# A change to a kernel

A Trainium2 kernel in raw Bass. Each change is traced through the code before it is run; then its result is given, and at the end why.

## The inputs

From the reference program:

~~~python
kernel_name = 'mk_adj_resnorm_d4_adj_r2_6f4469'
~~~

The reference program's inputs, by name, type and shape:

~~~text
x: float32 [8, 1024, 128]
adj: int32 [8, 1024, 1024]
L0_gnn_W: float32 [256, 128]
L0_gnn_b: float32 [128]
L1_gnn_W: float32 [128, 128]
L1_gnn_b: float32 [128]
L1_gnn_a: float32 [256]
L2_gnn_W: float32 [128, 128]
L2_gnn_a: float32 [256, 1]
L3_gnn_att_W: float32 [128, 128]
L3_gnn_W0: float32 [128, 128]
L3_gnn_b0: float32 [128]
L3_gnn_W1: float32 [128, 128]
L3_gnn_b1: float32 [128]
~~~

## The kernel

This version passes the check below. Parts that the changes do not touch are left out, as marked.

~~~python
import concourse.bass as bass
from concourse import mybir
from contextlib import ExitStack
F32 = mybir.dt.float32
BF16 = mybir.dt.bfloat16
F32R = mybir.dt.float32r
I32 = mybir.dt.int32
U32 = mybir.dt.uint32
ALU = mybir.AluOpType
ACT = mybir.ActivationFunctionType
AX = mybir.AxisListType
P = 128
SAMPLES = 25
NEG_SLOPE = 0.2
EPS = 1e-5
GROUP = 4
PARTS = 3
HALF = 4
RING = 3
LOWEST = -3.0e38
MASKED = 1000.0
GATHERED = (18, 17)
GATHERED_FIRST = 12
LATE = 6
PAUSE = 256
PAUSED = 1
PICKED = (SAMPLES - GATHERED[0], SAMPLES - GATHERED[1])
PICKS = PICKED[0] + PICKED[1]
MADE_BY = ("AA", "DA", "AA", "AA", "DD", "DA", "AA", "DD", "DA", "DD", "DD", "AA", "DD", "AA", "DD")
BESIDE = (1, 5, 8, 14)
PICKED_FIRST = SAMPLES - GATHERED_FIRST
FIRST_SHARE = 5
X_PARTS = 2
CHUNKS = 2
RSQRT_GUESS = float(0x5f3759df)
THIRD = 0.375 ** 0.5
class Signal:
    def __init__(self, ctx, nc, name, per, unit=1, ahead=0, first=None):
        self.sem = ctx.enter_context(nc.semaphore(name))
        self.per, self.unit, self.ahead = per, unit, ahead
        self.extra = 0 if first is None else first - per
    def at(self, b, k):
        extra = 0 if isinstance(b, int) and b == 0 else self.extra
        return b * (self.per * self.unit) + (k + self.ahead + extra) * self.unit
    def raised_by(self, instruction):
        return instruction.then_inc(self.sem, self.unit)
class Steps:
    def __init__(self, eng):
        self.settle = eng.drain
    def done(self, instruction):
        pass
    def link(self, instruction):
        self.settle()
FIRST_TILES = 12
FIRST_FEED = {0: [(0, 3)], 8: [(1, 0)], 13: [(1, 1)]}
FIRST_PACK = {0: (0, 2), 6: (0, 3), 10: (1, 0), 17: (1, 1)}
FIRST_TAKE = {12: (1, 0), 18: (1, 1)}
FIRST_SETUP = {4: 0, 5: 1}
FIRST_WORK = {1: [("members a", 0, 1)],
# ... lines 60 to 78 left out
FEED_PLACE = {0: 0, 1: 1, 2: 2, 3: 7}
FEED = {0: (1, 2), 1: (1, 3), 2: (2, 0), 3: (2, 1)}
SIDE = {"layer 0": [("keys", 1, 1)],
# ... lines 82 to 95 left out
def gathered_slots(b, t):
    return GATHERED_FIRST if isinstance(b, int) and b == 0 else GATHERED[t // HALF]
def gathered_up_to(b, t):
    return sum(gathered_slots(b, i) for i in range(t % RING, t + 1, RING))
def chunks_made(engine, q, c=0):
    return sum(by.count(engine) for by in MADE_BY[:q]) + (MADE_BY[q][:c].count(engine) if c else 0)
def half_and_slot(b, q):
    if isinstance(b, int) and b == 0:
        return divmod(q, PICKED_FIRST)
    return (0, q) if q < PICKED[0] else (1, q - PICKED[0])
def wanted(b, q):
    h, slot = half_and_slot(b, q)
    return 2 * (gathered_slots(b, h * HALF) + slot) + 1
def late_rows(t):
    return LATE if t == 7 else 0
def tops(b):
    return -(-gathered_slots(b, 0) // 8) * 8
def ring_tiles(i, tiles):
    return len(range(i, tiles, RING))
def exists(b, ahead, graphs, in_loop):
    return in_loop or b + ahead < graphs
def build_graph_layers(nc, x, adj, w0, b0, w1, b1, a1, w2, a2, watt, w3a, b3a, w3b, b3b, out):
    B, N, C = x.shape
    T = N // P
    PAIRS = T // 2
    G = N // GROUP
    GP = P // GROUP
    TOP = tops(1)
# ... lines 124 to 128 left out
    with ExitStack() as ctx:
        def sb(name, shape, dt=F32):
            return ctx.enter_context(nc.sbuf_tensor(name, shape, dt))
        def ps(name, shape, dt=F32):
            return ctx.enter_context(nc.psum_tensor(name, shape, dt))
        def signal(name, per, unit=1, ahead=0, first=None):
            return Signal(ctx, nc, name, per, unit, ahead, first)
        ident = sb("ident", [P, P])
# ... lines 137 to 185 left out
        pooled = sb("pooled", [P, T, C])
        xs = [sb(f"xs{i}", [P, T, C]) for i in range(2)]
        xt = sb("xt", [P, N])
        queries = sb("queries", [P, N])
        work = sb("work", [P, 3, N])
        relu_part = work[:, 0, :].rearrange("p (t c) -> p t c", t=T)
        exp_part = work[:, 1, :].rearrange("p (t c) -> p t c", t=T)
        probs_t = sb("probs_t", [P, T, N])
        pooled_t = probs_t[:, 0, :]
        first_packed = best_t[:, 0:2 * G].rearrange("p (i g) -> p i g", i=2)
        bias_in = work[0:PARTS, 1, P:P + 4 * P].rearrange("p (b a c) -> p b a c", b=4, a=1)
        gat_w = [probs_t[:, 0, 0:P], gat_w1[:, :]]
        gat_wt = [gat_wt0[:, :], probs_t[:, 0, P:2 * P]]
        bias_rest = work[0:PARTS, 2, 0:4 * P].rearrange("p (b a c) -> p b a c", b=4, a=1)
        bias_part = work[0:PARTS, 2, 4 * P:6 * P].bitcast(BF16).rearrange("p (b a c) -> p b a c", b=4, a=1)
        gat_arep = [work[:, 0, l * 2 * P:(l + 1) * 2 * P].rearrange("p (h c) -> p h c", h=2) for l in range(2)]
        b1_rep = work[:, 1, 0:P]
        group_key_i = queries[:, 0:G].bitcast(I32)
        values = sb("values", [P, T, C + 1])
        head = xt[:, :].rearrange("p (t c) -> p t c", t=T)
        iso_row = work[0:1, 2, :]
        x_sum = sb("x_sum", [P, 2])
        value_sum = sb("value_sum", [1, C + 1])
        n_nodes = sb("n_nodes", [1, 1])
        top_score = sb("top_score", [P, 2])
        recip_diag = sb("recip_diag", [P, 2, P])
        neg_top = sb("neg_top", [P, 1])
        crest = sb("crest", [P, 1])
        row_shift = sb("row_shift", [P, 1])
        col_shift = sb("col_shift", [P, 1])
        col_gap = sb("col_gap", [P, T])
        col_gain = sb("col_gain", [P, T])
        recip = sb("recip", [P, T])
        neg_max = sb("neg_max", [P, T])
        row_sum = sb("row_sum", [P, T])
        stats = sb("stats", [P, T, 6])
        moments = sb("moments", [P, T, 2])
# ... lines 223 to 228 left out
        big = ps("big", [P, 4 * 512])
        side = ps("side", [P, N])
        low, high = big[:, 0:N], big[:, N:2 * N]
        low_t = low.rearrange("p (t c) -> p t c", t=T)
        high_t = high.rearrange("p (t c) -> p t c", t=T)
        heads = big[:, :].rearrange("p (t c) -> p t c", t=T)
        side_t = side[:, :].rearrange("p (t c) -> p t c", t=T)
        gains = side[:, :]
        halves = [slice(0, 512), slice(512, 1024)]
        def pick_bank(b, q):
            if isinstance(b, int) and b == 0:
                return big[:, 0:512] if (PICKED_FIRST - 1 - q) % 2 == 0 else spare[:, :]
            return side[:, 512:1024] if q in BESIDE else spare[:, :]
        def chunk_of(b, m):
            return int(m >= (FIRST_SHARE if isinstance(b, int) and b == 0 else T // CHUNKS))
        def tiles_of(b, c):
            middle = FIRST_SHARE if isinstance(b, int) and b == 0 else T // CHUNKS
            return range(0, middle) if c == 0 else range(middle, T)
        def place_of(b, q, m):
            spare_place = isinstance(b, int) and b == 0 and q % 2 == 1 and m >= FIRST_SHARE
            return m + T - FIRST_SHARE if spare_place else m
        def hot_chunk(b, q, c):
            tiles = tiles_of(b, c)
            return hot[:, place_of(b, q, tiles[0]):place_of(b, q, tiles[-1]) + 1, :]
# ... lines 253 to 260 left out
        weights = ctx.enter_context(nc.semaphore("weights"))
        consts = ctx.enter_context(nc.semaphore("consts"))
        counting = ctx.enter_context(nc.semaphore("counting"))
        reps_ready = ctx.enter_context(nc.semaphore("reps_ready"))
        setup_psum = ctx.enter_context(nc.semaphore("setup_psum"))
        setup_done = ctx.enter_context(nc.semaphore("setup_done"))
# ... lines 267 to 273 left out
        first_read = ctx.enter_context(nc.semaphore("first_read"))
# ... lines 275 to 284 left out
        gathers_begun = ctx.enter_context(nc.semaphore("gathers_begun"))
        loads_begun = ctx.enter_context(nc.semaphore("loads_begun"))
# ... lines 287 to 313 left out
        q_psum = signal("q_psum", 1)
        q_ready = signal("q_ready", 1)
        xw_psum = signal("xw_psum", 4)
        xw_ready = signal("xw_ready", 4)
        logits_psum = signal("logits_psum", T)
        row_max = signal("row_max", T)
        att_exp = signal("att_exp", T)
        att_turned = signal("att_turned", T)
        att_t_ready = signal("att_t_ready", T)
        diag_ready = signal("diag_ready", T)
        att_heads = signal("att_heads", 4)
        att_tanh = signal("att_tanh", 4, ahead=1)
        block = ctx.enter_context(nc.Block())
        N_CONST = 11 + SAMPLES - GATHERED_FIRST + GROUP + HALF - 1
        loads = [(w0_sb[:, :, :], w0.rearrange("(h p) o -> p h o", p=P)),
                 (gat_w[0], w1), (gat_w[1], w2),
                 (gat_a[0][:, :], a1.rearrange("(h p) -> p h", p=P)),
                 (gat_a[1][:, :], a2.rearrange("(h p) a -> p (h a)", p=P)),
                 (b1_row[:, :], b1.rearrange("(a c) -> a c", a=1)),
                 (b1_col[:, :], b1.rearrange("(p a) -> p a", a=1)),
                 (watt_sb[:, :], watt), (w3_sb[0][:, :], w3a), (w3_sb[1][:, :], w3b),
                 ] + [(bias_in[:, i, :, :], bias.rearrange("(a b c) -> a b c", a=1, b=1).to_broadcast([PARTS, 1, P]))
                      for i, bias in enumerate((b0, b1, b3a, b3b))]
        WEIGHTS_IN = 16 * len(loads)
        @block.sync
        def _(sp):
            def load_adj(b, t, freed=None, count=None):
                source = adj_tiles[b, t]
                if freed is not None:
                    sp.wait_ge(freed.sem, count)
                    sp.sem_inc(loads_begun, 1)
                adj_loaded[t % 2].raised_by(sp.dma_start(adj_in[:, t % 2, :], source))
            def turn(b, slot, t):
                sp.wait_ge(adj_converted.sem, adj_converted.at(b, t + 1))
                sp.sem_inc(loads_begun, 1)
                adj_t_ready[t % 2].raised_by(sp.dma_start_transpose(adj_t[slot][:, :, t * P:(t + 1) * P],
                                                                    adj_bf[:, t % 2, :]))
            def turn_packed(b, pair):
                sp.wait_ge(packed_taken.sem, packed_taken.at(b, pair + 1))
                if not (isinstance(b, int) and b == 1 and pair == 0):
                    sp.sem_inc(loads_begun, 1)
                    sp.wait_ge(packed_read.sem, packed_read.at(b, pair))
                sp.sem_inc(loads_begun, 1)
                packed_turned.raised_by(sp.dma_start_transpose(
                    packed_t[:, :, :, :].rearrange("p h i g -> p (h i) g"),
                    group_bits[:, :, :].rearrange("p h n -> p (h n)")))
            def load_next(b, t):
                if isinstance(b, int) and b == 0 and t < 4:
                    sp.wait_ge(first_read, 1)
                load_adj(b, t, adj_converted, adj_converted.at(b, t - 1))
            def load_x(b, slot):
                if not (isinstance(b, int) and b < 2):
                    sp.wait_ge(out_stored.sem, out_stored.at(b - 1, 0))
                sp.dma_start(xs[slot][:, :, :], x_tiles[b]).then_inc(x_loaded[slot].sem, 16)
# ... lines 368 to 424 left out
        def _(pool):
            nc.gpsimd.memset(ident[:, :], 0.0).then_inc(consts, 1)
            nc.gpsimd.memset(pack_w[:, :], 0.0).then_inc(consts, 1)
            nc.gpsimd.memset(minus_one[:, :], -1.0).then_inc(consts, 1)
# ... lines 429 to 483 left out
        def _(act):
            def convert(b, slot, pair, graph, place):
                for t in (2 * pair, 2 * pair + 1):
                    act.wait_ge(adj_loaded[t % 2].sem, adj_loaded[t % 2].at(graph, place + 1))
                    if not (isinstance(b, int) and b == 0 and t < 2):
                        act.wait_ge(adj_t_ready[t % 2].sem, adj_t_ready[t % 2].at(b, t // 2))
                    adj_converted.raised_by(nc.scalar.activation(
                        adj_bf[:, t % 2, :], adj_in[:, t % 2, :], ACT.Copy,
                        accum_out=degree[slot][:, t:t + 1]))
            def narrow(b, t, place):
                act.wait_ge(adj_loaded[t % 2].sem, adj_loaded[t % 2].at(b, place + t // 2 + 1))
                if t >= 2:
                    act.wait_ge(logits_psum.sem, logits_psum.at(b, t - 1))
                adj_narrowed.raised_by(nc.scalar.activation(
                    adj_less_1[:, t % 2, :], adj_in[:, t % 2, :], ACT.Identity, bias=minus_one[:, 0:1]))
# ... lines 499 to 513 left out
            def make_hot(b, q):
                h, s = half_and_slot(b, q)
                s += gathered_slots(b, h * HALF) - GATHERED_FIRST
                first = isinstance(b, int) and b == 0
                for c in range(CHUNKS):
                    if (first and c == 0) or (not first and MADE_BY[q][c] != "A"):
                        continue
                    chunk = hot_chunk(b, q, c)
                    made = q if first else chunks_made("A", q, c)
                    tiles = tiles_of(b, c)
                    act.wait_ge(count_taken.sem, count_taken.at(b, T * h + tiles[-1] + 1))
                    if not first:
                        act.wait_ge(hot_used.sem, hot_used.at(b, CHUNKS * (q - 1) + c + 1))
                    elif q >= 2:
                        act.wait_ge(hot_used.sem, hot_used.at(b, CHUNKS * (q - 2) + c + 1))
                    hot_apart.raised_by(nc.scalar.activation(
                        chunk, running[:, tiles[0]:tiles[-1] + 1, :], ACT.Abs, bias=minus_count[:, s:s + 1]))
                    act.wait_ge(hot_apart.sem, hot_apart.at(b, made + 1))
                    hot_made.raised_by(nc.scalar.activation(
                        chunk, chunk.bitcast(F32), ACT.Relu, scale=-1.0, bias=plus_one[:, 0:1]))
            def take_packed(b, pair):
                act.wait_ge(packed_ready.sem, packed_ready.at(b, pair + 1))
                if not (isinstance(b, int) and b == 1 and pair == 0):
                    act.wait_ge(packed_turned.sem, packed_turned.at(b, pair))
                packed_taken.raised_by(nc.scalar.copy(group_bits[:, :, :], packed[:, :, :]))
            def take_fed(b, layer, in_loop):
                ahead, pair = FEED[layer]
                if exists(b, ahead, B, in_loop):
                    take_packed(b + ahead, pair)
            def feed(b, slot, layer, in_loop):
                ahead, pair = FEED[layer]
                if exists(b, ahead, B, in_loop):
                    convert(b + ahead, (slot + ahead) % 2, pair, b, FEED_PLACE[layer])
            def take_xt(b, layer):
                if layer == 0 and not (isinstance(b, int) and b == 0):
                    act.wait_ge(x_normed.sem, x_normed.at(b, 0))
                for h in range(2):
                    act.wait_ge(x_turned.sem, x_turned.at(b, 2 * layer + h + 1))
                    xt_ready.raised_by(nc.scalar.activation(xt[:, halves[h]], low[:, halves[h]], ACT.Copy,
                                                            accum_out=x_sum[:, h:h + 1]))
            def norm_half(b, slot, layer):
                act.wait_ge(norm_scale.sem, norm_scale.at(b, layer + 1))
                for t in range(T // 2, T):
                    if layer == 3 and t == T - 1:
                        act.wait_ge(x_normed.sem, x_normed.at(b, 4))
                    last = nc.scalar.activation(xs[slot][:, t, :], xs[slot][:, t, :], ACT.Identity,
                                                scale=rstd[:, t:t + 1], bias=offset[:, t:t + 1])
                x_normed2.raised_by(last)
            def take_xw(b, step, src):
                for h in range(2):
                    tiles = slice(HALF * h, HALF * h + HALF)
                    act.wait_ge(xw_psum.sem, xw_psum.at(b, 2 * step + h + 1))
                    xw_ready.raised_by(nc.scalar.copy(values[:, tiles, 0:C], src[:, tiles, :]))
            def gat(b, slot, layer, in_loop):
# ... lines 568 to 595 left out
                for h in range(2):
# ... lines 597 to 600 left out
                    elu_ready.raised_by(nc.scalar.activation(exp_part[:, tiles, :], exp_part[:, tiles, :], ACT.Relu,
                                                             scale=-1.0, bias=plus_one[:, 0:1]))
                if exists(b, 1, B, in_loop):
                    make_hot(b + 1, 5 if layer == 1 else 8)
                take_fed(b, layer, in_loop)
                norm_half(b, slot, layer)
            def graph(b, slot, in_loop):
                take_xt(b, 0)
                act.wait_ge(iso_turned.sem, iso_turned.at(b, 1))
                iso_ready.raised_by(nc.scalar.copy(iso_row[:, :], side[0:1, :]))
                feed(b, slot, 0, in_loop)
                if exists(b, 1, B, in_loop):
# ... lines 613 to 621 left out
                place = 3 if exists(b, 2, B, in_loop) else 2 if exists(b, 1, B, in_loop) else -2
                take_xw(b, 0, low_t)
                for t in range(2):
                    narrow(b, t, place)
                for t in range(T + 2):
                    if t < T:
                        act.wait_ge(row_max.sem, row_max.at(b, t + 1))
                        if t >= 3:
                            act.wait_ge(att_turned.sem, att_turned.at(b, t - 2))
                        att_exp.raised_by(nc.scalar.activation(work[:, t % 3, :], (low, high)[t % 2], ACT.Exp,
                                                               bias=neg_max[:, t:t + 1],
                                                               accum_out=row_sum[:, t:t + 1]))
                        if t + 2 < T:
                            narrow(b, t + 2, place)
                    if t >= 2:
                        act.wait_ge(att_turned.sem, att_turned.at(b, t - 1))
                        att_t_ready.raised_by(nc.scalar.copy(probs_t[:, :, (t - 2) * P:(t - 1) * P], side_t))
                if exists(b, 1, B, in_loop):
                    make_hot(b + 1, 11)
                for h in range(2):
                    act.wait_ge(att_heads.sem, att_heads.at(b, h + 1))
                    att_tanh.raised_by(nc.scalar.activation(xt[:, halves[h]], low[:, halves[h]], ACT.Tanh))
                take_xw(b, 1, high_t)
                feed(b, slot, 3, in_loop)
                if exists(b, 1, B, in_loop):
                    make_hot(b + 1, 13)
                act.wait_ge(att_tanh.sem, att_tanh.at(b, 2))
                act.wait_ge(xw_ready.sem, xw_ready.at(b, 4))
                for h in range(2):
                    tiles = slice(HALF * h, HALF * h + HALF)
                    act.wait_ge(att_heads.sem, att_heads.at(b, 2 + h + 1))
                    att_tanh.raised_by(nc.scalar.activation(head[:, tiles, :], low_t[:, tiles, :], ACT.Tanh))
                take_fed(b, 3, in_loop)
                if exists(b, 2, B, in_loop):
                    for j in range(T):
                        take_count(b + 2, 0, j)
                norm_half(b, slot, 3)
            def first_feed(b, pair):
                convert(b, b, pair, 0, b * T // 2 + pair - FIRST_TILES // 2)
            def take_setup(part):
                act.wait_ge(setup_psum, part + 1)
                if part == 0:
                    for l in range(2):
                        nc.scalar.copy(gat_wt[l], side[:, l * P:(l + 1) * P])
                    nc.scalar.copy(score_bias[:, 0:1], side[:, 256:257])
                    nc.scalar.mul(neg_score_bias[:, 0:1], side[:, 256:257], -1.0)
                    nc.scalar.mul(score_bias[:, 1:2], side[:, 256:257], 0.0)
                    nc.scalar.mul(neg_score_bias[:, 1:2], side[:, 256:257], 0.0).then_inc(setup_done, 1)
                else:
                    for l in range(2):
                        last = nc.scalar.copy(gat_srow[l][:, :, :], high[:, l * 2 * P:(l + 1) * 2 * P].rearrange(
                            "p (h c) -> p h c", h=2))
                    last.then_inc(setup_done, 1)
            first_feed(0, 0)
            act.wait_ge(consts, N_CONST)
            nc.scalar.copy(group_key[:, :], group_key_i).then_inc(setup_done, 1)
            att_tanh.raised_by(nc.scalar.mul(ident_masked[:, :], ident[:, :], MASKED))
            for pair in range(1, 3):
                first_feed(0, pair)
# ... lines 681 to 699 left out
        def _(pe):
# ... lines 701 to 723 left out
            def spare_counted(b, h):
                pe.wait_ge(count_taken.sem, count_taken.at(b, T * h + T))
            def spare_maxed(b, q):
                pe.wait_ge(pick_maxed.sem, pick_maxed.at(b, q + 1))
            def count(b, slot, h, j):
                if j:
                    pe.wait_ge(count_taken.sem, count_taken.at(b, T * h + j))
                    nc.tensor.matmul(spare[:, :], count_rest[:, :], adj_t[slot][:, j - 1, halves[h]], start=False,
                                     stop=False, skip_group_check=True)
                count_psum.raised_by(nc.tensor.matmul(spare[:, :], count_through[:, :], adj_t[slot][:, j, halves[h]],
                                                      start=(j == 0), stop=(j == T - 1), skip_group_check=True))
            def count_in_two(b, slot, h, j):
                bank = side[:, 0:512] if j % 2 else spare[:, :]
                if j >= 2:
                    pe.wait_ge(count_taken.sem, count_taken.at(b, T * h + j - 1))
                    nc.tensor.matmul(bank, count_rest[:, :], adj_t[slot][:, j - 2, halves[h]], start=False,
                                     stop=False, skip_group_check=True)
                if j >= 1:
                    nc.tensor.matmul(bank, count_all[:, :], adj_t[slot][:, j - 1, halves[h]], start=(j == 1),
                                     stop=False, skip_group_check=True)
                count_psum.raised_by(nc.tensor.matmul(bank, count_through[:, :], adj_t[slot][:, j, halves[h]],
                                                      start=(j == 0), stop=(j >= T - 2), skip_group_check=True))
            def count_first(b, slot):
                for j in range(T):
                    count_in_two(b, slot, 0, j)
            def pick_tiles(b, q, tiles):
                for m in tiles:
                    c = chunk_of(b, m)
                    if m == tiles_of(b, c)[0]:
                        if isinstance(b, int) and b == 0:
                            made = (hot_ready, hot_made)[c]
                            pe.wait_ge(made.sem, made.at(b, q + 1))
                        elif MADE_BY[q][c] == "D":
                            pe.wait_ge(hot_ready.sem, hot_ready.at(b, chunks_made("D", q, c) + 1))
                        else:
                            pe.wait_ge(hot_made.sem, hot_made.at(b, chunks_made("A", q, c) + 1))
                    for part in range(X_PARTS):
                        last = nc.tensor.matmul(pick_bank(b, q), x_parts[part][:, m, :], hot[:, place_of(b, q, m), :],
                                                start=(m == 0 and part == 0),
                                                stop=(m == T - 1 and part == X_PARTS - 1))
                    if m == tiles_of(b, c)[-1]:
                        hot_used.raised_by(last)
            def pick(b, q):
                if q == 0:
                    pe.wait_ge(x_split.sem, x_split.at(b, 1))
                pick_tiles(b, q, range(T))
            def feed(b, slot, layer, in_loop):
                ahead, pair = FEED[layer]
                if exists(b, ahead, B, in_loop):
                    pack(b + ahead, (slot + ahead) % 2, pair)
            def pick_around_feed(b, slot, q, layer, in_loop):
                half = T // CHUNKS
                pick_tiles(b + 1, q, range(half))
                feed(b, slot, layer, in_loop)
                pick_tiles(b + 1, q, range(half, T))
            def add_bias(dst, i):
                for h in range(2):
                    nc.tensor.matmul(dst[:, HALF * h:HALF * h + HALF, :], ones_bf[:, :],
                                     bias_parts[:, i, :, :].to_broadcast([PARTS, HALF, P]),
                                     start=True, stop=False, skip_group_check=True)
            def project(dst, w, tiles, biased):
                for t in tiles:
                    last = nc.tensor.matmul(dst[:, t, :], xt[:, t * P:(t + 1) * P], w, start=not biased,
                                            stop=True, skip_group_check=True)
                return last
            def turn_x(b, slot, layer):
                for h in range(2):
                    if layer:
                        half_normed = (x_normed, x_normed2)[h]
                        pe.wait_ge(half_normed.sem, half_normed.at(b, layer))
                    for t in range(HALF * h, HALF * h + HALF):
                        last = nc.tensor.transpose(low[:, t * P:(t + 1) * P], xs[slot][:, t, :], ident[:, :])
                    x_turned.raised_by(last)
# ... lines 797 to 879 left out
            def graph(b, slot, in_loop):
                pe.wait_ge(x_loaded[slot].sem, x_loaded[slot].at(b, 2 - slot))
                if not (isinstance(b, int) and b == 0):
                    pe.wait_ge(att_tanh.sem, att_tanh.at(b, 0))
                turn_x(b, slot, 0)
                pe.wait_ge(rows_ready.sem, rows_ready.at(b, PAIRS))
# ... lines 886 to 889 left out
                for t in range(T):
                    last = nc.tensor.transpose(side[0:1, t * P:(t + 1) * P], isolated[slot][:, t:t + 1],
                                               ident[:, :])
                iso_turned.raised_by(last)
                pe.wait_ge(xt_ready.sem, xt_ready.at(b, 2))
                add_bias(low_t, 0)
                project(low_t, w0_sb[:, 0, :], range(T), True)
                for h in range(2):
                    tiles = range(4 * h, 4 * h + 4)
                    pe.wait_ge(rows_pooled.sem, rows_pooled.at(b, 4 * h + 4))
                    for t in tiles:
                        last = nc.tensor.transpose(high[:, t * P:(t + 1) * P], pooled[:, t, :], ident[:, :])
                    pooled_turned.raised_by(last)
                    pe.wait_ge(pooled_t_ready.sem, pooled_t_ready.at(b, h + 1))
                    for t in tiles:
                        last = nc.tensor.matmul(low_t[:, t, :], pooled_t[:, t * P:(t + 1) * P], w0_sb[:, 1, :],
                                                start=False, stop=True, skip_group_check=True)
                    sage_psum.raised_by(last)
                if exists(b, 1, B, in_loop):
                    pick(b + 1, 0)
                pe.wait_ge(iso_ready.sem, iso_ready.at(b, 1))
                if exists(b, 1, B, in_loop):
# ... lines 912 to 915 left out
                for h in range(2):
                    pe.wait_ge(xt_ready.sem, xt_ready.at(b, 6 + h + 1))
                    last = nc.tensor.matmul(high[:, halves[h]], watt_sb[:, :], xt[:, halves[h]], start=True,
                                            stop=True)
                q_psum.raised_by(last)
                add_bias(low_t, 2)
                for h in range(2):
                    xw_psum.raised_by(project(low_t, w3_sb[0][:, :], range(HALF * h, HALF * h + HALF), True))
                pe.wait_ge(q_ready.sem, q_ready.at(b, 1))
                pe.wait_ge(xw_ready.sem, xw_ready.at(b, 2))
                def first_step(h, tiles):
                    for m in tiles:
                        last = nc.tensor.matmul(low[:, halves[h]], values[:, m, 0:C], probs_t[:, m, halves[h]],
                                                start=(m == 0), stop=(m == T - 1))
                    return last
                for t in range(T + 2):
                    if t == 2 and exists(b, 1, B, in_loop):
                        spare_maxed(b + 1, 8)
                        pick(b + 1, 9)
                    if t == 6 and exists(b, 1, B, in_loop):
                        spare_maxed(b + 1, 9)
                        pick(b + 1, 10)
                    if t < T:
                        if t >= 2:
                            pe.wait_ge(att_exp.sem, att_exp.at(b, t - 1))
                        for half in halves:
                            nc.tensor.matmul((low, high)[t % 2][:, half], queries[:, t * P:(t + 1) * P],
                                             xt[:, half], start=True, stop=False, skip_group_check=True)
                        pe.wait_ge(adj_narrowed.sem, adj_narrowed.at(b, t + 1))
                        for half in halves:
                            last = nc.tensor.matmul((low, high)[t % 2][:, half], ident_masked[:, :],
                                                    adj_less_1[:, t % 2, half], start=False, stop=True,
                                                    skip_group_check=True)
                        logits_psum.raised_by(last)
                    if t == T:
                        pe.wait_ge(att_exp.sem, att_exp.at(b, T - 1))
                    if t >= T:
                        first_step(0, range(2 * (t - T), 2 * (t - T) + 2))
                    if t >= 2:
                        pe.wait_ge(diag_ready.sem, diag_ready.at(b, t - 1))
                        if t >= 3:
                            pe.wait_ge(att_t_ready.sem, att_t_ready.at(b, t - 2))
                        for m in range(T):
                            last = nc.tensor.matmul(side_t[:, m, :], work[:, (t - 2) % 3, m * P:(m + 1) * P],
                                                    recip_diag[:, t % 2, :], start=True, stop=True)
                        att_turned.raised_by(last)
                att_heads.raised_by(first_step(0, range(4, T)))
                pe.wait_ge(att_t_ready.sem, att_t_ready.at(b, T))
                att_heads.raised_by(first_step(1, range(T)))
                if exists(b, 1, B, in_loop):
                    spare_maxed(b + 1, 10)
                    pick(b + 1, 11)
                add_bias(high_t, 3)
                for h in range(2):
                    pe.wait_ge(att_tanh.sem, att_tanh.at(b, h + 1))
                    xw_psum.raised_by(project(high_t, w3_sb[1][:, :], range(HALF * h, HALF * h + HALF), True))
                if exists(b, 1, B, in_loop):
                    spare_maxed(b + 1, 11)
                    pick(b + 1, 12)
                pe.wait_ge(xw_ready.sem, xw_ready.at(b, 4))
                for t in range(T):
                    for m in range(T):
                        last = nc.tensor.matmul(low_t[:, t, :], probs_t[:, m, t * P:(t + 1) * P], values[:, m, 0:C],
                                                start=(m == 0), stop=(m == T - 1))
                    if t % HALF == HALF - 1:
                        att_heads.raised_by(last)
                    if t == 5 and exists(b, 1, B, in_loop):
                        spare_maxed(b + 1, 12)
                        pick(b + 1, 13)
                if exists(b, 1, B, in_loop):
                    feed(b, slot, 3, in_loop)
                    pick(b + 1, 14)
                    if exists(b, 2, B, in_loop):
                        spare_maxed(b + 1, 13)
                        count_first(b + 2, slot)
            def set_up(part):
                if part == 0:
# ... lines 993 to 995 left out
                    for l in range(2):
                        nc.tensor.transpose(side[:, l * P:(l + 1) * P], gat_w[l], ident[:, :])
                    for h in range(2):
                        last = nc.tensor.matmul(side[:, 256:257], b1_rep, gat_a[0][:, h:h + 1],
                                                start=(h == 0), stop=(h == 1))
                else:
                    pe.wait_ge(setup_done, 2)
                    for l in range(2):
                        w = gat_w[0] if l == 0 else gat_wt[1]
                        for h in range(2):
                            last = nc.tensor.matmul(high[:, (2 * l + h) * P:(2 * l + h + 1) * P], w,
                                                    gat_arep[l][:, h, :], start=True, stop=True)
                last.then_inc(setup_psum, 1)
            pe.wait_ge(consts, N_CONST)
# ... lines 1010 to 1012 left out
            for q in range(2 * PICKED_FIRST):
                if q >= 2:
                    spare_maxed(0, q - 2)
                if q == PICKED_FIRST - 1:
                    spare_maxed(0, q - 1)
                    for j in range(T):
                        count_in_two(0, 0, 1, j)
                        pick_tiles(0, q, [j])
                else:
                    if q == PICKED_FIRST:
# ... lines 1023 to 1035 left out
        def _(dve):
            steps = Steps(dve)
            done, settle, link = steps.done, steps.settle, steps.link
            def bc(ap, shape):
                return ap.to_broadcast(shape)
            def top_lists(dst, src, count):
                for k in range(0, count, 8):
                    if k:
                        for i in range(2):
                            done(nc.vector.match_replace(out=src[i], in_to_replace=dst[:, i, k - 8:k],
                                                         in_values=src[i], imm_value=0.0))
                        settle()
                    for i in range(2):
                        done(nc.vector.max(dst[:, i, k:k + 8], src[i]))
                    settle()
# ... lines 1051 to 1096 left out
            def sort_members(b, slot, pair):
                k = tops(b)
                top_lists(top_members, [members[:, i, :, 0:k] for i in range(2)], k)
# ... lines 1100 to 1113 left out
            def find_members(b, slot, pair):
                for stage in (split_keys, sort_members, list_rows):
                    stage(b, slot, pair)
# ... lines 1117 to 1141 left out
            def pool_first_half(b, slot, t):
                ring = rows_gathered[t % RING]
                dve.wait_ge(ring.sem, ring.at(b, gathered_up_to(b, t)))
                done(nc.vector.tensor_reduce(
                    pooled[:, t, 0:C // 2], gathered[:, t % RING, :].rearrange("p (k c) -> p c k", c=C)[
                        :, 0:C // 2, 0:gathered_slots(b, t)], AX.X, ALU.max))
            def pool_second_half(b, slot, t):
                link(nc.vector.tensor_reduce(
                    pooled[:, t, C // 2:C], gathered[:, t % RING, :].rearrange("p (k c) -> p c k", c=C)[
                        :, C // 2:C, 0:gathered_slots(b, t)], AX.X, ALU.max))
                rows_pooled.raised_by(nc.vector.tensor_scalar(
                    pooled[:, t, :], pooled[:, t, :], connected[slot][:, t:t + 1], pool_floor[slot][:, t:t + 1],
                    ALU.mult, ALU.max))
            def side_work(b, slot, place, in_loop):
                stages = {"keys": find_keys, "members": find_members, "pool": pool_tile,
                          "pool a": pool_first_half, "pool b": pool_second_half,
                          "members a": split_keys, "members b": sort_members, "members c": list_rows}
                for stage, ahead, i in SIDE[place]:
                    if exists(b, ahead, B, in_loop):
                        stages[stage](b + ahead, (slot + ahead) % 2, i)
            def split_x(b, slot):
                dve.wait_ge(x_loaded[slot].sem, x_loaded[slot].at(b, 2 - slot))
                if not (isinstance(b, int) and b == 0):
                    dve.wait_ge(hot_used.sem, hot_used.at(b, 0))
                link(nc.vector.tensor_copy(x_parts[0][:, :, :], xs[slot][:, :, :]))
                x_split.raised_by(nc.vector.tensor_tensor(x_parts[1][:, :, :], xs[slot][:, :, :],
                                                          x_parts[0][:, :, :].bitcast(F32), ALU.subtract))
            def make_hot(b, q, chunks=range(CHUNKS)):
                h, s = half_and_slot(b, q)
                first = isinstance(b, int) and b == 0
                for c in chunks:
                    if (first and c == 1) or (not first and MADE_BY[q][c] != "D"):
                        continue
                    tiles = tiles_of(b, c)
                    dve.wait_ge(count_taken.sem, count_taken.at(b, T * h + tiles[-1] + 1))
                    if q or not first:
                        dve.wait_ge(hot_used.sem, hot_used.at(b, CHUNKS * (q - 1) + c + 1))
                    hot_ready.raised_by(nc.vector.tensor_scalar(
                        hot_chunk(b, q, c), running[:, tiles[0]:tiles[-1] + 1, :],
                        float(wanted(b, q)), None, ALU.is_equal))
            def max_pick(b, q):
                h, s = half_and_slot(b, q)
                settle()
                dve.wait_ge(hot_used.sem, hot_used.at(b, CHUNKS * (q + 1)))
                picked = pick_bank(b, q)
                if s == 0:
                    pick_maxed.raised_by(nc.vector.tensor_copy(best_t[:, halves[h]], picked))
                else:
                    pick_maxed.raised_by(nc.vector.tensor_tensor(best_t[:, halves[h]], best_t[:, halves[h]],
                                                                 picked, ALU.max))
            def half_stats(slot, h):
                for t in range(HALF * h, HALF * h + HALF):
                    done(nc.vector.bn_stats(stats[:, t, :], xs[slot][:, t, :]))
# ... lines 1195 to 1259 left out
                def take_heads(h):
                    tiles = slice(HALF * h, HALF * h + HALF)
                    dve.wait_ge(gat_heads.sem, gat_heads.at(b, (l * T + HALF * h + HALF) // 2))
                    link(nc.vector.reciprocal(recip[:, tiles], heads[:, tiles, C]))
                    head_scaled.raised_by(nc.vector.tensor_tensor(
                        relu_part[:, tiles, :], heads[:, tiles, 0:C],
                        recip[:, tiles].rearrange("p (t a) -> p t a", a=1).to_broadcast([P, HALF, C]), ALU.mult))
                def add_heads(h):
                    tiles = slice(4 * h, 4 * h + 4)
                    dve.wait_ge(head_scaled.sem, head_scaled.at(b, 2 * l + h + 1))
                    link(nc.vector.scalar_tensor_tensor(out=xs[slot][:, tiles, :], in0=relu_part[:, tiles, :],
                                                        scalar=0.0, in1=xs[slot][:, tiles, :],
                                                        op0=ALU.max, op1=ALU.add))
                    dve.wait_ge(elu_ready.sem, elu_ready.at(b, 2 * l + h + 1))
                    link(nc.vector.scalar_tensor_tensor(out=xs[slot][:, tiles, :], in0=exp_part[:, tiles, :],
                                                        scalar=-1.0, in1=xs[slot][:, tiles, :],
                                                        op0=ALU.mult, op1=ALU.add))
                    half_stats(slot, h)
# ... lines 1278 to 1290 left out
            def graph(b, slot, in_loop):
                flat = xs[slot][:, :, :].rearrange("p t c -> p (t c)")
                side_work(b, slot, "layer 0", in_loop)
                for h in range(2):
                    dve.wait_ge(pooled_turned.sem, pooled_turned.at(b, h + 1))
                    pooled_t_ready.raised_by(nc.vector.tensor_tensor(pooled_t[:, halves[h]], high[:, halves[h]],
                                                                     best_t[:, halves[h]], ALU.max))
                if exists(b, 1, B, in_loop):
                    split_x(b + 1, 1 - slot)
                for h in range(2):
                    dve.wait_ge(sage_psum.sem, sage_psum.at(b, h + 1))
                    link(nc.vector.scalar_tensor_tensor(out=flat[:, halves[h]], in0=low[:, halves[h]], scalar=0.0,
                                                        in1=flat[:, halves[h]], op0=ALU.max, op1=ALU.add))
                    half_stats(slot, h)
                if exists(b, 1, B, in_loop):
# ... lines 1306 to 1311 left out
                    max_pick(b + 1, 7)
                    max_pick(b + 1, 8)
                    make_hot(b + 1, 9)
                side_work(b, slot, "attention", in_loop)
                for t in range(T + 1):
                    if t < T:
                        dve.wait_ge(logits_psum.sem, logits_psum.at(b, t + 1))
                        row_max.raised_by(nc.vector.tensor_reduce(neg_max[:, t:t + 1], (low, high)[t % 2], AX.X,
                                                                  ALU.max, negate=True))
                    if t >= 1:
                        dve.wait_ge(att_exp.sem, att_exp.at(b, t))
                        link(nc.vector.reciprocal(recip[:, t - 1:t], row_sum[:, t - 1:t]))
                        if t >= 3:
                            dve.wait_ge(att_turned.sem, att_turned.at(b, t - 2))
                        diag_ready.raised_by(nc.vector.tensor_scalar(
                            recip_diag[:, (t + 1) % 2, :], ident[:, :], recip[:, t - 1:t], None, ALU.mult))
                    if f"tile {t}" in SIDE:
                        side_work(b, slot, f"tile {t}", in_loop)
                    if t == 4 and picks:
                        max_pick(b + 1, 9)
                        make_hot(b + 1, 10)
                    if t == T and picks:
                        max_pick(b + 1, 10)
                side_work(b, slot, "steps", in_loop)
                if picks:
                    max_pick(b + 1, 11)
                    make_hot(b + 1, 12)
                side_work(b, slot, "last step", in_loop)
                if picks:
                    max_pick(b + 1, 12)
                for h in range(2):
                    dve.wait_ge(att_tanh.sem, att_tanh.at(b, 2 + h + 1))
                    link(nc.vector.tensor_tensor(
                        flat[:, halves[h]], flat[:, halves[h]],
                        head[:, HALF * h:HALF * h + HALF, :].rearrange("p t c -> p (t c)"), ALU.add))
                    half_stats(slot, h)
                    if h == 0:
# ... lines 1349 to 1370 left out
            def repeat_weights(b, slot, i):
                dve.wait_ge(weights, WEIGHTS_IN)
                for l in range(2):
                    for h in range(2):
                        nc.vector.tensor_copy(gat_arep[l][:, h, :], bc(gat_a[l][:, h:h + 1], [P, P]))
                nc.vector.tensor_copy(b1_rep, bc(b1_col[:, 0:1], [P, P])).then_inc(reps_ready, 1)
                nc.vector.memset(ones_bf[:, :], 1.0)
# ... lines 1378 to 1390 left out
            def first_work(q):
                stages = {"keys": find_keys, "members a": split_keys, "members b": sort_members,
                          "members c": list_rows, "pool": pool_tile, "repeat": repeat_weights, "bias": split_bias}
                for stage, b, i in FIRST_WORK.get(q, []):
                    stages[stage](b, b, i)
# ... lines 1396 to 1410 left out
_INS = ['x', 'adj', 'L0_gnn_W', 'L0_gnn_b', 'L1_gnn_W', 'L1_gnn_b', 'L1_gnn_a', 'L2_gnn_W', 'L2_gnn_a',
        'L3_gnn_att_W', 'L3_gnn_W0', 'L3_gnn_b0', 'L3_gnn_W1', 'L3_gnn_b1']
def kernel(**inputs):
# ... lines 1414 to 1419 left out
    for name in _INS:
        a = _np.ascontiguousarray(inputs[name])
        arrays[f"in_{name}_dram"] = a
        args.append(nc.dram_tensor(f"in_{name}_dram", a.shape, _mybir.dt.from_np(a.dtype), kind="ExternalInput").ap())
    out = nc.dram_tensor("out_0_dram", inputs["x"].shape, _mybir.dt.float32, kind="ExternalOutput").ap()
# ... lines 1425 to 1428 left out
~~~

## The check

Each version is built for the chip and then run in the instruction-level simulator with its race detector on. The run must end, and the outputs must be finite and agree with the reference within bounds. A version can fail by a data race, a semaphore race, a deadlock, NaN or inf, wrong values, a read of memory that it has not written, or a refusal by the build. The simulator fills memory that was never written with NaN and refuses most reads of bytes that still belong to an earlier tile.

## Change 1, to the kernel above

~~~diff
--- before.py
+++ after.py
@@ -192,6 +192,7 @@
         exp_part = work[:, 1, :].rearrange("p (t c) -> p t c", t=T)
         probs_t = sb("probs_t", [P, T, N])
         pooled_t = probs_t[:, 0, :]
+        first_rows = work[:, 2, :].rearrange("p (t c) -> p t c", t=T)
         first_packed = best_t[:, 0:2 * G].rearrange("p (i g) -> p i g", i=2)
         bias_in = work[0:PARTS, 1, P:P + 4 * P].rearrange("p (b a c) -> p b a c", b=4, a=1)
         gat_w = [probs_t[:, 0, 0:P], gat_w1[:, :]]
@@ -208,7 +209,6 @@
         value_sum = sb("value_sum", [1, C + 1])
         n_nodes = sb("n_nodes", [1, 1])
         top_score = sb("top_score", [P, 2])
-        recip_diag = sb("recip_diag", [P, 2, P])
         neg_top = sb("neg_top", [P, 1])
         crest = sb("crest", [P, 1])
         row_shift = sb("row_shift", [P, 1])
@@ -320,8 +320,10 @@
         att_exp = signal("att_exp", T)
         att_turned = signal("att_turned", T)
         att_t_ready = signal("att_t_ready", T)
-        diag_ready = signal("diag_ready", T)
-        att_heads = signal("att_heads", 4)
+        recip_ready = signal("recip_ready", 1)
+        att_heads = signal("att_heads", 2 * T)
+        first_turned = signal("first_turned", 2)
+        first_ready = signal("first_ready", 2)
         att_tanh = signal("att_tanh", 4, ahead=1)
         block = ctx.enter_context(nc.Block())
         N_CONST = 11 + SAMPLES - GATHERED_FIRST + GROUP + HALF - 1
@@ -638,19 +640,26 @@
                         att_t_ready.raised_by(nc.scalar.copy(probs_t[:, :, (t - 2) * P:(t - 1) * P], side_t))
                 if exists(b, 1, B, in_loop):
                     make_hot(b + 1, 11)
+                act.wait_ge(recip_ready.sem, recip_ready.at(b, 1))
+                for t in range(T):
+                    act.wait_ge(att_heads.sem, att_heads.at(b, t + 1))
+                    last = nc.scalar.activation(first_rows[:, t, :], low_t[:, t, :], ACT.Tanh, scale=recip[:, t:t + 1])
+                    if t % HALF == HALF - 1:
+                        att_tanh.raised_by(last)
                 for h in range(2):
-                    act.wait_ge(att_heads.sem, att_heads.at(b, h + 1))
-                    att_tanh.raised_by(nc.scalar.activation(xt[:, halves[h]], low[:, halves[h]], ACT.Tanh))
+                    act.wait_ge(first_turned.sem, first_turned.at(b, h + 1))
+                    first_ready.raised_by(nc.scalar.copy(xt[:, halves[h]], side[:, halves[h]]))
                 take_xw(b, 1, high_t)
                 feed(b, slot, 3, in_loop)
                 if exists(b, 1, B, in_loop):
                     make_hot(b + 1, 13)
-                act.wait_ge(att_tanh.sem, att_tanh.at(b, 2))
+                act.wait_ge(first_ready.sem, first_ready.at(b, 2))
                 act.wait_ge(xw_ready.sem, xw_ready.at(b, 4))
-                for h in range(2):
-                    tiles = slice(HALF * h, HALF * h + HALF)
-                    act.wait_ge(att_heads.sem, att_heads.at(b, 2 + h + 1))
-                    att_tanh.raised_by(nc.scalar.activation(head[:, tiles, :], low_t[:, tiles, :], ACT.Tanh))
+                for t in range(T):
+                    act.wait_ge(att_heads.sem, att_heads.at(b, T + t + 1))
+                    last = nc.scalar.activation(head[:, t, :], low_t[:, t, :], ACT.Tanh, scale=recip[:, t:t + 1])
+                    if t % HALF == HALF - 1:
+                        att_tanh.raised_by(last)
                 take_fed(b, 3, in_loop)
                 if exists(b, 2, B, in_loop):
                     for j in range(T):
@@ -923,11 +932,16 @@
                     xw_psum.raised_by(project(low_t, w3_sb[0][:, :], range(HALF * h, HALF * h + HALF), True))
                 pe.wait_ge(q_ready.sem, q_ready.at(b, 1))
                 pe.wait_ge(xw_ready.sem, xw_ready.at(b, 2))
-                def first_step(h, tiles):
-                    for m in tiles:
-                        last = nc.tensor.matmul(low[:, halves[h]], values[:, m, 0:C], probs_t[:, m, halves[h]],
+                def attend(t):
+                    for m in range(T):
+                        last = nc.tensor.matmul(low_t[:, t, :], probs_t[:, m, t * P:(t + 1) * P], values[:, m, 0:C],
                                                 start=(m == 0), stop=(m == T - 1))
-                    return last
+                    att_heads.raised_by(last)
+                def turn_first(h):
+                    pe.wait_ge(att_tanh.sem, att_tanh.at(b, h + 1))
+                    for t in range(HALF * h, HALF * h + HALF):
+                        last = nc.tensor.transpose(side[:, t * P:(t + 1) * P], first_rows[:, t, :], ident[:, :])
+                    first_turned.raised_by(last)
                 for t in range(T + 2):
                     if t == 2 and exists(b, 1, B, in_loop):
                         spare_maxed(b + 1, 8)
@@ -950,24 +964,30 @@
                     if t == T:
                         pe.wait_ge(att_exp.sem, att_exp.at(b, T - 1))
                     if t >= T:
-                        first_step(0, range(2 * (t - T), 2 * (t - T) + 2))
+                        for i in range(2 * (t - T), 2 * (t - T) + 2):
+                            attend(i)
                     if t >= 2:
-                        pe.wait_ge(diag_ready.sem, diag_ready.at(b, t - 1))
+                        pe.wait_ge(att_exp.sem, att_exp.at(b, t - 1))
                         if t >= 3:
                             pe.wait_ge(att_t_ready.sem, att_t_ready.at(b, t - 2))
                         for m in range(T):
-                            last = nc.tensor.matmul(side_t[:, m, :], work[:, (t - 2) % 3, m * P:(m + 1) * P],
-                                                    recip_diag[:, t % 2, :], start=True, stop=True)
+                            last = nc.tensor.transpose(side_t[:, m, :], work[:, (t - 2) % 3, m * P:(m + 1) * P],
+                                                       ident[:, :])
                         att_turned.raised_by(last)
-                att_heads.raised_by(first_step(0, range(4, T)))
-                pe.wait_ge(att_t_ready.sem, att_t_ready.at(b, T))
-                att_heads.raised_by(first_step(1, range(T)))
+                for t in range(4, T):
+                    if t == T - 1:
+                        pe.wait_ge(att_t_ready.sem, att_t_ready.at(b, T))
+                    attend(t)
+                turn_first(0)
                 if exists(b, 1, B, in_loop):
                     spare_maxed(b + 1, 10)
-                    pick(b + 1, 11)
+                    pick_tiles(b + 1, 11, range(T // CHUNKS))
+                turn_first(1)
+                if exists(b, 1, B, in_loop):
+                    pick_tiles(b + 1, 11, range(T // CHUNKS, T))
                 add_bias(high_t, 3)
                 for h in range(2):
-                    pe.wait_ge(att_tanh.sem, att_tanh.at(b, h + 1))
+                    pe.wait_ge(first_ready.sem, first_ready.at(b, h + 1))
                     xw_psum.raised_by(project(high_t, w3_sb[1][:, :], range(HALF * h, HALF * h + HALF), True))
                 if exists(b, 1, B, in_loop):
                     spare_maxed(b + 1, 11)
@@ -977,8 +997,7 @@
                     for m in range(T):
                         last = nc.tensor.matmul(low_t[:, t, :], probs_t[:, m, t * P:(t + 1) * P], values[:, m, 0:C],
                                                 start=(m == 0), stop=(m == T - 1))
-                    if t % HALF == HALF - 1:
-                        att_heads.raised_by(last)
+                    att_heads.raised_by(last)
                     if t == 5 and exists(b, 1, B, in_loop):
                         spare_maxed(b + 1, 12)
                         pick(b + 1, 13)
@@ -1318,13 +1337,6 @@
                         dve.wait_ge(logits_psum.sem, logits_psum.at(b, t + 1))
                         row_max.raised_by(nc.vector.tensor_reduce(neg_max[:, t:t + 1], (low, high)[t % 2], AX.X,
                                                                   ALU.max, negate=True))
-                    if t >= 1:
-                        dve.wait_ge(att_exp.sem, att_exp.at(b, t))
-                        link(nc.vector.reciprocal(recip[:, t - 1:t], row_sum[:, t - 1:t]))
-                        if t >= 3:
-                            dve.wait_ge(att_turned.sem, att_turned.at(b, t - 2))
-                        diag_ready.raised_by(nc.vector.tensor_scalar(
-                            recip_diag[:, (t + 1) % 2, :], ident[:, :], recip[:, t - 1:t], None, ALU.mult))
                     if f"tile {t}" in SIDE:
                         side_work(b, slot, f"tile {t}", in_loop)
                     if t == 4 and picks:
@@ -1332,6 +1344,8 @@
                         make_hot(b + 1, 10)
                     if t == T and picks:
                         max_pick(b + 1, 10)
+                dve.wait_ge(att_exp.sem, att_exp.at(b, T))
+                recip_ready.raised_by(nc.vector.reciprocal(recip[:, :], row_sum[:, :]))
                 side_work(b, slot, "steps", in_loop)
                 if picks:
                     max_pick(b + 1, 11)
~~~

### Trace

1. The diff, in order.
 - `first_rows` is a new view of `work[:, 2, :]`. `recip_diag` is removed.
 - `diag_ready` is removed. `recip_ready` (1 per graph), `first_turned` (2) and `first_ready` (2) are added. `att_heads` goes from 4 to 2*T = 16 per graph.
 - ACT: the first Tanh runs per tile from `low_t` into `first_rows` with `scale=recip`, then `side` is copied to `xt` by halves. The second Tanh runs per tile into `head`.
 - PE: `attend(t)` replaces `first_step`, and `turn_first(h)` transposes `first_rows` into `side`. The probability turn becomes a plain transpose that waits on `att_exp`. Pick 11 is split, the projection waits on `first_ready`, and `att_heads` is raised on every tile of the second step.
 - DVE: the per-tile reciprocal and diagonal are removed. One reciprocal of `row_sum` is added after the loop.

2. `work` slots. `work[:, t % 3, :]` gives exp 5 slot 2, exp 6 slot 0 and exp 7 slot 1. Does ACT overwrite exp 5 in slot 2 too early? PE reads slot 2 at its trip t=7. ACT's trip T+1 waits `att_turned.at(b, 8)`, which comes after that read. `first_rows` is written only after this, so the slot is free. Earlier, exp t waits `att_turned.at(b, t - 2)`, which covers the transpose of t-3 in the same slot.

3. The probability transpose. At t=2 PE waits `att_exp` 1 and reads slot 0. At t=5 it waits `att_exp` 4 and `att_t_ready` 3, reads slot 0, and `side` is free. At t=9 it waits `att_exp` 8 and `att_t_ready` 7. Input, identity and PSUM are all fp32, so the operands are legal. The removed `diag_ready` wait protected only `recip_diag`. Reuse of `low`/`high` by logits is still held by `att_exp.at(b, t - 1)`, which itself follows `row_max`.

4. Readiness of `probs_t` for `attend`. Tile t needs column block t, which is `att_t_ready` t+1. At t=8 PE has waited count 5 (from trip 7), and attends 0 and 1. At t=9 it has 6, and attends 2 and 3. After the loop it has 7, and attends 4, 5 and 6; tile 7 waits for 8. All are covered. `values` is covered by `xw_ready` 2. Overwriting `low` at t=8 follows `att_exp` 7, the exp of t=6. The exp of t=7 reads `high`.

5. Accumulation groups. `attend(0)` finishes all eight matmuls before `attend(1)` sets `start` in the same bank. The PSUM page says such a start clears bits and not data, so the finished tile survives.

6. Numerics. Row n of probs @ values is divided by `row_sum[n]`. In `low_t[:, t, :]` the nodes lie on partitions, so `recip[:, t:t+1]` is the right per-partition scale for ACT. `turn_first` then produces the channel-by-node form in `xt`. The second step uses the same unnormalised probabilities and scales again, so the result is mathematically the same.

7. `recip`. DVE waits `att_exp` 8, then writes all eight columns, and ACT waits `recip_ready` 1. A later overwrite by `take_heads` in the next graph follows DVE's waits on `att_tanh` 3 and 4, which come after ACT's last reads. `row_sum` of the next graph is written after ACT has passed `recip_ready`. Both directions are closed.

8. Semaphore totals. `att_heads` gets 8 from `attend` plus 8 from the second step, 16 in all. ACT waits 1..8 and T+1..T+8. `att_tanh` gets 2 plus 2, still 4, and its `ahead=1` increment is unchanged. `first_turned` and `first_ready` get 2 each. The counts agree.

9. Deadlock? `turn_first(0)` needs `att_tanh` 1, which needs `recip_ready`. DVE raises that after `max_pick(b + 1, 10)`, and pick 10 was issued at PE trip 6. ACT's `make_hot` 11 needs pick 10 finished. PE's first half of pick 11 needs `pick_maxed` for 10. DVE's `max_pick` 11 comes after `recip_ready`. No cycle appears. The bodies of the stages in `side_work` are partly left out.

10. `side` and `xt`. `turn_first(0)` writes `side` after `att_t_ready` 8, so ACT's last copy of `side_t` is over. ACT copies bank half 0 after `first_turned` 1, while `turn_first(1)` writes `side[:, 512:1024]`, another bank. Pick 11 uses `spare`, since 11 is not in `BESIDE`. Pick 14 uses `side`'s second half, and PE has waited `first_ready` 2 by then. `xt` is overwritten after `first_turned`, behind the logits matmuls that read it; the TensorE page has matmuls complete in program order. The second Tanh into `head` waits for `xw_ready` 4, past the projections.

11. Banks of `low` during the first step. 512 fp32 fill a 2 KiB bank, so tiles 0-3 share the first bank and tiles 4-7 the second. Can ACT read one tile while PE writes its neighbour? For tiles 0-3, ACT first passes `att_turned` 8, which PE raises after `attend(3)`, so that bank is quiet. For tile 4, ACT waits only `att_heads.at(b, 5)`. PE goes on with `attend(5)`, `attend(6)` and `attend(7)` into the same bank, and none of them waits for a Tanh. `attend(7)` waits `att_t_ready` 8, which precedes every Tanh. Nothing orders `attend(7)` against ACT's read of tile 4. The delay from `make_hot` and four Tanhs may keep them apart in time, but it is not an ordering.

12. Banks in the second step. PE raises `att_heads` after tile t=0 (count 9) and starts eight matmuls into `low_t[:, 1, :]` with no wait. ACT wakes at 9 and runs `nc.scalar.activation(head[:, 0, :], low_t[:, 0, :], ...)`. Both engines use bank 0 of `low` on all four quadrants, at columns 0-127 and 128-255. The removed `if t % HALF == HALF - 1` was what kept ACT out until all four tiles of a bank were written. Here the overlap is likely in actual time as well: once ACT is caught up, each tile is read while the next is written. The Trainium skill's PSUM page says a TensorE write and a ScalarE read on one bank and quadrant at once collide, even at disjoint columns, and asks for guarding by bank and quadrant.

13. Does any other line close step 12? PE's next waits are `spare_maxed(b + 1, 12)` after t=5, which concerns DVE and comes too late, and the pick 13 waits. The loop over t has no `att_tanh` wait. It stays open. The printed hand-offs in the old code (`sage_psum`, `xw_psum`, `x_turned`, `gat_heads`, old `att_heads`) are released by whole banks, which the change gives up.

14. Weighing. Values, counts, slots and liveness close. The one open fault is the shared PSUM bank between PE's writes and ACT's per-tile Tanh reads, nearly certain in the second step and possible in the first. The bytes themselves are disjoint, so a detector that looked only at bytes would let it through. Since a PSUM bank conflict counts as a race in this check, the forecast is a data race.

Verdict before the run: it fails with a data race (chance of passing: 24 in 100).

### Result

The version failed with a data race.

~~~text
PsumBankConflict: PSUM bank conflict (core 0): Activation READ(big) and the earlier PE WRITE(big) both use PSUM bank 3, partitions 0-31, and nothing orders them: the earlier instruction is PE instruction #1195 and engine Activation is only synchronized with PE instructions through #1171.
Prior Instruction I-9683 :  PE Matmult out=[dt.float32@big_set+896:[[2048, 128], [1, 128]]] in=[dt.float32@values_set+903:[[1032, 128], [1, 128]], dt.float32@probs_t_set+8064:[[8192, 128], [1, 128]]] start_tensor_calc=False stop_tensor_calc=True tile_size=(128, 128) tile_position=(0, 0)  update:S[att_heads]++1
Current Instruction I-5904 : ACT Activation wait:S[att_heads]>=5 out=[dt.float32@work_set+2560:[[3072, 128], [1, 128]]] in=[dt.float32@big_set+512:[[2048, 128], [1, 128]], 0, dt.float32@recip_set+4:[[8, 128], [1, 1]], 0] func=ActivationFunctionType.Tanh 
~~~

## Trying a fix

Step 11 found this: Activation waits `S[att_heads]>=5` and reads tile 4 (`big_set+512`), while PE #1195, the end of `attend(7)`, writes `big_set+896` in the same bank, unordered beyond #1171. Step 12's second-step wait has the same slip, so both are mended.

~~~diff
--- before.py
+++ after.py
@@ -643,5 +643,5 @@
                 act.wait_ge(recip_ready.sem, recip_ready.at(b, 1))
                 for t in range(T):
-                    act.wait_ge(att_heads.sem, att_heads.at(b, t + 1))
+                    act.wait_ge(att_heads.sem, att_heads.at(b, t - t % HALF + HALF))
                     last = nc.scalar.activation(first_rows[:, t, :], low_t[:, t, :], ACT.Tanh, scale=recip[:, t:t + 1])
                     if t % HALF == HALF - 1:
@@ -657,5 +657,5 @@
                 act.wait_ge(xw_ready.sem, xw_ready.at(b, 4))
                 for t in range(T):
-                    act.wait_ge(att_heads.sem, att_heads.at(b, T + t + 1))
+                    act.wait_ge(att_heads.sem, att_heads.at(b, T + t - t % HALF + HALF))
                     last = nc.scalar.activation(head[:, t, :], low_t[:, t, :], ACT.Tanh, scale=recip[:, t:t + 1])
                     if t % HALF == HALF - 1:
~~~

The thresholds become 4 and 8, then 12 and 16, so each Tanh follows all writes to its bank. PE still raises 16 per graph. No cycle appears: PE reaches counts 8 and 16 without needing a Tanh of the same step, and the pick waits are those of the old whole-bank hand-off. The remaining risk is a fault hidden in the left-out stages, for example one that leaned on the removed DVE waits. Chance of passing: 86 in 100.

The patched version passed the check.

The simulator's race detector reports no race in the patched version. No run on a chip is shown. The patch cures the fault: each Tanh now waits for the last write to its bank. It gives up the overlap of a tile's Tanh with the matmuls of its neighbours in that bank. `att_heads` keeps its 16 increments per graph, of which only every fourth is now waited for. The second-step edit was not run alone.

## Why change 1 failed

The rule is that a TensorE write and a ScalarE read of one PSUM bank and quadrant must be ordered one way or the other, even when their columns are disjoint. The message names the bank, the partitions and the missing order. The Trainium skill's PSUM page agrees: such accesses collide when they overlap in time, and the reader mostly gets wrong data.

Before the change, one `att_heads` increment per half guarded a whole bank. A chip would be harmed whenever the two overlap in time; no chip run is shown.

The trace in hindsight. The forecast was right. Step 11 decided it, naming tile 4, `att_heads.at(b, 5)` and the unguarded `attend(5)` to `attend(7)`.

Step 3 is false in "protected only `recip_diag`": DVE waited for `att_exp.at(b, t)` before raising `diag_ready`, so that wait also carried the order of ACT's write of `work` before PE's read. Up to t = T PE's other `att_exp` waits gave that order too, and at t = T + 1 its wait for `att_t_ready` 7 did, which ACT raises after the exp of t=7. The new `att_exp.at(b, t - 1)` wait replaces it.

Step 14 ranked the second step ahead, with the first only "possible". The checker judges missing order and stopped at the first step. The race of step 12 was not run in isolation; the patched version removes it too.

The patched version leaves the lines behind steps 2, 7 and 9 as they were, and passes. Step 9 leaned on left-out stage bodies and said so.

To carry over. When a hand-off from TensorE to another engine is made finer, look at every matmul that writes the PSUM bank and quadrants being read, not merely the tile's own columns. Each must be ordered before the read, by the count waited for or by another wait, or be ordered after the read.
